# A change to a kernel

A Trainium2 kernel in raw Bass. Each change is traced through the code before it is run; then its result is given, and at the end why.

## The inputs

From the reference program:

~~~python
kernel_name = 'mk_decoder_preln_d2_seqx_r8_f08f6e'
~~~

The reference program's inputs, by name, type and shape:

~~~text
x: float32 [8, 128, 128]
ctx_768: float32 [8, 77, 96]
L0_attn_Wq: float32 [128, 1024]
L0_attn_Wkv: float32 [128, 2048]
L0_attn_Wo: float32 [1024, 128]
L0_attn_bo: float32 [128]
L0_attn_rel_emb: float32 [32, 16]
L0_xattn_Wq: float32 [128, 128]
L0_xattn_bq: float32 [128]
L0_xattn_Wk: float32 [96, 128]
L0_xattn_bk: float32 [128]
L0_xattn_Wv: float32 [96, 128]
L0_xattn_bv: float32 [128]
L0_xattn_Wo: float32 [128, 128]
L0_xattn_bo: float32 [128]
L0_ffn_gate_w: float32 [16, 128]
L0_ffn_expert_bias: float32 [16]
L0_ffn_w_gate: float32 [16, 128, 128]
L0_ffn_w_up: float32 [16, 128, 128]
L0_ffn_w_down: float32 [16, 128, 128]
L0_ffn_shared_gate_w: float32 [128, 128]
L0_ffn_shared_up_w: float32 [128, 128]
L0_ffn_shared_down_w: float32 [128, 128]
L1_attn_Wqkv: float32 [128, 384]
L1_attn_bqkv: float32 [384]
L1_attn_Wout: float32 [128, 128]
L1_attn_bout: float32 [128]
L1_attn_gamma: float32 [128]
L1_attn_beta: float32 [128]
L1_attn_W1: float32 [128, 512]
L1_attn_b1: float32 [512]
L1_attn_W2: float32 [512, 128]
L1_attn_b2: float32 [128]
L1_xattn_Wq: float32 [128, 128]
L1_xattn_bq: float32 [128]
L1_xattn_Wk: float32 [96, 128]
L1_xattn_bk: float32 [128]
L1_xattn_Wv: float32 [96, 128]
L1_xattn_bv: float32 [128]
L1_xattn_Wo: float32 [128, 128]
L1_xattn_bo: float32 [128]
L1_ffn_Wg: float32 [128, 8]
L1_ffn_W1: float32 [8, 128, 512]
L1_ffn_b1: float32 [8, 512]
L1_ffn_W2: float32 [8, 512, 128]
L1_ffn_b2: float32 [8, 128]
~~~

## The kernel

This version passes the check below. Parts that the changes do not touch are left out, as marked.

~~~python
from contextlib import ExitStack
import numpy as np
import concourse.bass as bass
from concourse import mybir
F32 = mybir.dt.float32
BF16 = mybir.dt.bfloat16
F32R = mybir.dt.float32r
ALU = mybir.AluOpType
ACT = mybir.ActivationFunctionType
AX = mybir.AxisListType.X
P = 128
B = 8
T = B * P
PAIRS = B // 2
PT2 = 2 * P
H = 16
DH0 = 64
DH = P // H
NKV = 77
CKV = 96
# ... lines 21 to 30 left out
NG = 4
# ... lines 32 to 38 left out
def shape_constants():
    head = np.arange(P) // DH
    head_of = (head[:, None] == np.arange(H)[None, :]).astype(np.float32)
    own = np.zeros((P, H), np.float32)
    for _, rows, h0, nh in BLOCKS:
        at = 0
        for h in range(h0, h0 + nh):
            n = P // STRIDES[h]
            own[at:at + n, h] = 1.0
            at += n
        assert at == rows
    rel = np.arange(P - 1, -P, -1)
    n = -rel
    ret = (n < 0).astype(np.int32) * 16
    n = np.abs(n)
    large = 8 + (np.log(np.maximum(n, 1).astype(np.float32) / np.float32(8))
                 / np.float32(np.log(16.0)) * np.float32(8)).astype(np.int32)
    bucket = ret + np.where(n < 8, n, np.minimum(large, 15))
    hot = (np.arange(32)[:, None] == bucket[None, :]).astype(np.float32)
    hot = np.concatenate([hot, np.zeros((32, 1), np.float32)], 1)
    pick = np.zeros((CKV, E0, P), np.float32)
    for e in range(E0):
        pick[[e, 32 + e, 64 + e], e, :] = 1.0
    earlier = (np.arange(P)[:, None] < np.arange(P)[None, :]).astype(np.float32)
    rank = np.broadcast_to(np.arange(E1, 0, -1, dtype=np.float32), (P, E1))
    in_group = (head[:, None] % HG == np.arange(HG)[None, :]).astype(np.float32)
    wide = np.concatenate([np.eye(P, dtype=np.float32), earlier, head_of, own, rank, in_group], 1)
    return np.ascontiguousarray(wide), hot, pick.reshape(CKV, E0 * P)
def program(nc, a, out, scratch, spread0, kstack):
    ctx = ExitStack()
    def tools(stack, tag):
        def sb(name, shape, dt=F32):
            return stack.enter_context(nc.sbuf_tensor(f"{tag}{name}", shape, dt))
        def ps(name, shape=(P, 512), dt=F32):
            return stack.enter_context(nc.psum_tensor(f"{tag}{name}", list(shape), dt))
        def sem(name):
            return stack.enter_context(nc.semaphore(f"{tag}{name}"))
        return sb, ps, sem
    sb, _, gsem = tools(ctx, "")
    x_all = sb("x_all", [P, B, P])
    xn_all = sb("xn_all", [P, B, P])
    xnT_all = sb("xnT_all", [P, T])
    consts = sb("consts", [P, 2 * P + 2 * H + E1 + HG])
    ident = consts[:, 0:P]
    earlier_f = consts[:, P:2 * P]
    head_of = consts[:, 2 * P:2 * P + H]
    own = consts[:, 2 * P + H:2 * P + 2 * H]
    rank = consts[:, 2 * P + 2 * H:2 * P + 2 * H + E1]
# ... lines 87 to 97 stand in the diff
    ones = sb("ones", [P, P], BF16)
    gate_w = sb("gate_w", [P, E0])
    ebias = sb("ebias", [P, E0])
    wg = sb("wg", [P, E1])
# ... lines 102 to 111 left out
    stats = sb("stats", [P, B, 6])
    stats_done, mv_done, rstd_done, normed, turn_done, copied = (
        gsem(s) for s in ("ln_stats", "ln_mv", "ln_rstd", "ln_normed", "ln_turned", "ln_copied"))
    norms = [0]
# ... lines 116 to 122 stand in the diff
            half = slice(HB * h, HB * h + HB)
            for b in range(HB * h, HB * h + HB):
                dve.bn_stats(stats[:, b, :], x_all[:, b, :]).then_inc(stats_done, 1)
            for b in range(HB * h, HB * h + HB):
# ... lines 127 to 129 left out
            dve.tensor_scalar(var[:, half], mv[:, half, 1], LN_EPS, None, ALU.add).then_inc(mv_done, 1)
        for b in range(B):
            dve.wait_ge(rstd_done, 2 * n + b // HB + 1)
            dve.tensor_scalar(xn_all[:, b, :], x_all[:, b, :], mv[:, b, 0:1], rstd[:, b:b + 1],
                              ALU.subtract, ALU.mult).then_inc(normed, 1)
    def norm_gpsimd(pool, n):
        for h in range(2):
            half = slice(HB * h, HB * h + HB)
            pool.wait_ge(mv_done, (B + 2) * n + (HB + 1) * (h + 1))
            pool.tensor_tensor(rstd[:, half], var[:, half], eps_pow[:, half], ALU.pow).then_inc(rstd_done, 1)
    def norm_tensor(pe, n, turned, half=None):
        for b in range(B) if half is None else range(HB * half, HB * half + HB):
            pe.wait_ge(normed, B * n + b + 1)
            pe.transpose(turned[b // 4][:, P * (b % 4):P * (b % 4) + P], xn_all[:, b, :], ident).then_inc(turn_done, 1)
    def norm_scalar(act, n, turned, half=None):
        for j in range(2) if half is None else (half,):
            act.wait_ge(turn_done, B * n + 4 * j + 4)
            act.activation(xnT_all[:, 512 * j:512 * j + 512], turned[j], ACT.Copy).then_inc(copied, 1)
    def layer_norm(tag, loads=None):
        with ExitStack() as st:
            _, ps, _ = tools(st, tag)
            turned = [ps(f"turned{j}")[:, :] for j in range(2)]
# ... lines 152 to 165 left out
            def _(pe):
                norm_tensor(pe, n, turned)
            @block.scalar
            def _(act):
                norm_scalar(act, n, turned)
    def setup_and_bias(bias0, w0):
        wq, wkv, wo = w0
        with ExitStack() as st:
# ... lines 174 to 183 left out
            ctxT = sb("ctxT", [CKV, B * NKV])
            wk = sb("wk", [CKV, 2, P])
            wv = sb("wv", [CKV, 2 * P])
# ... lines 187 to 195 left out
            def _(sp):
# ... lines 197 to 208 left out
                sp.dma_start(wq[:, :], a["L0_attn_Wq"]).then_inc(ld_w, 16)
                sp.dma_start(wkv[:, :], a["L0_attn_Wkv"]).then_inc(ld_w, 16)
                sp.dma_start(wo[:, :, :], a["L0_attn_Wo"].rearrange("(c p) n -> p c n", p=P)).then_inc(ld_rest, 16)
                n = 1
# ... lines 213 to 218 stand in the diff
                    sp.dma_start(rows[:, k, :], a[name].rearrange("(o n) -> o n", o=1).to_broadcast([P, P])).then_inc(ld_rest, 16)
                    n += 1
                sp.wait_ge(ld_x, 16)
                assert n == REST_LOADS
            @block.scalar
            def _(act):
# ... lines 225 to 229 left out
                act.dma_start(cols[:, :], a["cols"]).then_inc(ld_ctx, 16)
# ... lines 231 to 233 left out
                for l in range(2):
                    for j in range(2):
                        act.wait_ge(k_mm, 2 * l + j + 1)
                        act.activation(ctx_kT[l][:, 4 * j:4 * j + 4, :], p_k[2 * l + j][:, 0:4 * NKV], ACT.Identity,
                                       bias=cols[:, 3 * l + 1:3 * l + 2]).then_inc(k_out, 1)
# ... lines 239 to 241 left out
                norm_scalar(act, 0, [k[:, :] for k in p_k[2:4]])
            @block.tensor
            def _(pe):
# ... lines 245 to 257 left out
                norm_tensor(pe, 0, [k[:, :] for k in p_k[2:4]])
            @block.vector
            def _(dve):
# ... lines 261 to 265 left out
                for c in range(PAIRS):
                    dve.wait_ge(v_mm, 2 * c + 2)
                    for l in range(2):
                        src = p_v[c % 2][:, :, P * l:P * l + P].rearrange("p b (h d) -> p b h d", d=DH)
                        dve.tensor_tensor(vx[l][:, 2 * c:2 * c + 2, :, 0:DH], src,
                                          free(bv[l][:, :], [[0, 2], [DH, H], [1, DH]]), ALU.add).then_inc(v_out, 1)
# ... lines 272 to 277 left out
    def attention0(bias0, w0, setup_sems):
        wq, wkv, wo = w0
        SC = float(DH0) ** -0.5
        G = 2 * H // NG
        with ExitStack() as st:
# ... lines 283 to 301 left out
            sbk = [ps(f"score{j}", (P, NG, P)) for j in range(2)]
            tb = [ps(f"turn{j}", (P, NG, P)) for j in range(2)]
            ob = [ps(f"pv{j}", (P, NG, P)) for j in range(2)]
# ... lines 305 to 320 left out
            def _(pe):
                pe.wait_ge(ld_w, 32)
                def body(i, last):
# ... lines 324 to 340 left out
                    if i is None:
# ... lines 342 to 344 left out
                        pe.wait_ge(ld_rest, 16 * REST_LOADS)
# ... lines 346 to 390 left out
                    for t in range(4):
# ... lines 392 to 396 left out
                        for c in range(4):
                            at = P * (4 * half + c)
# ... lines 399 to 408 left out
            def _(act):
                def body(i, last):
                    def fill_out(k):
# ... lines 412 to 414 left out
                        if what == 0:
                            if hg >= 2:
                                act.wait_ge(S["scores_done"], G * i + 2 * hg - 2)
                            for half in range(2):
                                at = slice(64 * half, 64 * half + 64)
# ... lines 420 to 428 left out
                    if i is None:
                        act.activation(xs[:, :], xnT_all[:, 0:PT2], ACT.Copy).then_inc(S["xs_ready"], 1)
# ... lines 431 to 464 left out
            def _(dve):
# ... lines 466 to 468 left out
                with dve.Fori(0, PAIRS, 1) as i:
                    for n in range(G + 2):
                        if n < G:
# ... lines 472 to 476 left out
                            dve.scalar_tensor_tensor(out=s[k][:, :, :], in0=sbk[k][:, :, :], scalar=SC,
                                                     in1=bias0[:, NG * hg:NG * hg + NG, :], op0=ALU.mult,
                                                     op1=ALU.add).then_inc(S["biased"], 1)
# ... lines 480 to 482 left out
                            dve.tensor_tensor(s[k][:, :, :], s[k][:, :, :], free(m[:, k, :], [[1, NG], [0, P]]),
                                              ALU.subtract).then_inc(S["shifted"], 1)
                        if n >= 2:
# ... lines 486 to 488 left out
                            dve.reciprocal(r[:, g % 2, :], ob[g % 2][:, :, DH0]).then_inc(S["recip_done"], 1)
# ... lines 490 to 497 left out
                    dve.tensor_tensor(y[:, :, :], ob[0][:, 0:2, :], free(bo_a0, [[0, 2], [1, P]]),
                                      ALU.add).then_inc(S["y_free"], 1)
                    dve.wait_ge(S["y_free"], i + 2)
                    xp = x_all[:, bass.ds(2 * i, 2), :]
                    dve.tensor_tensor(xp, xp, y[:, :, :], ALU.add).then_inc(x_done, 1)
            @block.sync
            def _(sp):
# ... lines 505 to 513 left out
                def store_part(l, part, which):
                    for g in range(4):
                        sp.dma_start(kstack[l, :, 32 * part:32 * part + 32, g, :].rearrange("b r k -> r b k"),
# ... lines 517 to 531 left out
            def _(pool):
                pool.memset(one[:, :], 1.0).then_inc(S["one_set"], 1)
                pool.wait_ge(S["one_set"], 1)
                for l in range(2):
# ... lines 536 to 541 left out
                    pool.tensor_tensor(k_lo[:, :], whole, k_hi[:, :].bitcast(F32), ALU.subtract).then_inc(S["k_split"], 1)
# ... lines 543 to 545 left out
                    for which, (src, done) in enumerate(((k_hi, "blk_hi_done"), (k_lo, "blk_lo_done"))):
                        for b in range(B):
                            pool.tensor_tensor(blk[which][:, b, :].rearrange("p (h k) -> p h k", h=HG),
                                               free(src[:, NKV * b:NKV * b + NKV].bitcast(F32), [[0, HG], [1, NKV]]),
# ... lines 550 to 556 left out
                for e in range(E0 + 1):
                    hi, lo = (k[:, e, :, :].rearrange("p k m -> p (k m)") for k in (we_hi, we_lo))
                    pool.wait_ge(S[f"landed{e % 2}"], 16 * (e // 2 + 1))
                    pool.tensor_tensor(hi, raw[e % 2][:, :], free(one[:, :], [[0, 3 * P]]), ALU.mult).then_inc(we_split, 1)
                    pool.wait_ge(we_split, 2 * e + 1)
                    pool.tensor_tensor(lo, raw[e % 2][:, :], hi.bitcast(F32), ALU.subtract).then_inc(we_split, 1)
    def cross_attention(l, loads=None):
        SC = float(DH) ** -0.5
        STEPS = 2 * B
        SLOTS = B + 2
        KEYS = 4
# ... lines 568 to 574 stand in the diff
            p = [sb(f"p{j}", [P, 2, HG, NKV]) for j in range(2)]
            pT = [sb(f"pT{j}", [NKV, 2, HG * P]) for j in range(2)]
            m = [sb(f"m{j}", [P, 2, HG]) for j in range(2)]
            oS = [sb(f"oS{j}", [P, 4 * P]) for j in range(2)]
# ... lines 579 to 581 left out
            sbk = [ps(f"score{j}", (P, 2, 512)) for j in range(2)]
            tb = ps("turn", (P, 2, 512))
            ob = ps("pv", (P, 4 * P))
            bk = ps("back", (P, 4 * P))
            back = bk[:, :].rearrange("p (h c) -> p h c", c=32)
            norms[0] += 1
            norm = norms[0]
            turned = [tb[:, j, :] for j in range(2)]
            SPARE = HG * NKV
# ... lines 591 to 605 stand in the diff
            block = st.enter_context(nc.Block())
            def batch_at(n, lag):
                b, odd = divmod(n - lag, 2)
# ... lines 609 to 630 stand in the diff
                for b in range(KEYS, B):
                    sp.wait_ge(S["scores_done"], since["scores_done"] + 2 * (b - KEYS) + 2)
# ... lines 633 to 647 stand in the diff
                        if n >= STEPS:
                            pe.wait_ge(S["shifted"], since["shifted"] + STEPS)
                        else:
                            pe.wait_ge(S[bank_read], since[bank_read] + n - 1)
                        if b >= 1:
                            pe.wait_ge(S["x_out"], since["x_out"] + b)
                        pe.matmul(sbk[n % 2][:, 0, SPARE:SPARE + P], oT[b % 2][:, :], wox[l][:, :], start=True,
                                  stop=True).then_inc(S["y_done"], 1)
                    if n < STEPS:
                        b = n // 2
                        if n >= 2:
# ... lines 659 to 667 stand in the diff
                                           ks[b % KEYS][:, g, :], start=True, stop=True)
                        mm.then_inc(S["scores_done"], 1)
                    k, odd = divmod(n - 6, 2)
                    if not odd and 0 <= k < SLOTS:
                        if k < B:
                            pe.wait_ge(S["normed"], since["normed"] + k + 1)
                            mm = pe.transpose(bk[:, 0:P], o[k % 2][:, :], ident)
                        else:
                            pe.wait_ge(S["oT_out"], since["oT_out"] + B)
                            pe.wait_ge(S["xT_out"], since["xT_out"] + k - 2)
                        if k >= 2:
                            pe.wait_ge(S["xn_done"], since["xn_done"] + k - 1)
                            mm = pe.transpose(bk[:, P:2 * P], xn_all[:, k - 2, :], ident)
                        mm.then_inc(S["slot_done"], 1)
                    k = n - 2
                    if 0 <= k < STEPS:
# ... lines 684 to 687 left out
                        for u in range(2):
                            hg = 2 * (k % 2) + u
                            for j in range(HG):
                                mm = pe.matmul(ob[32 * j:32 * j + VW, P * hg:P * hg + P], vx[l][:, b, HG * hg + j, :],
# ... lines 692 to 703 left out
                    if b is not None:
# ... lines 705 to 707 left out
                        if b >= 3:
                            pe.wait_ge(S["xT_out"], since["xT_out"] + b - 2)
                        for hg in range(4):
                            mm = pe.transpose(bk[:, P * hg:P * hg + P], oS[b % 2][:, P * hg:P * hg + P], ident)
                        mm.then_inc(S["back_done"], 1)
# ... lines 713 to 722 stand in the diff
                    if not odd and 0 <= k < SLOTS:
                        act.wait_ge(S["slot_done"], since["slot_done"] + k + 1)
                        if k < B:
                            if k >= 2:
                                act.wait_ge(S["y_done"], since["y_done"] + k - 1)
                            act.activation(oT[k % 2][:, :], bk[:, 0:P], ACT.Copy).then_inc(S["oT_out"], 1)
                        if k >= 2:
                            act.activation(xnT_all[:, P * (k - 2):P * (k - 1)], bk[:, P:2 * P],
                                           ACT.Copy).then_inc(S["xT_out"], 1)
                    b = batch_at(n, 3)
                    if b is not None:
# ... lines 734 to 736 left out
                        act.activation(oS[b % 2][:, :], ob[:, :], ACT.Copy).then_inc(S["o_out"], 1)
# ... lines 738 to 746 left out
                            act.wait_ge(S["turn_done"], since["turn_done"] + n - 1)
                        act.activation(p[n % 2][:, :, :, :], s[n % 2][:, :, :, :], ACT.Exp,
                                       scale=SC).then_inc(S["exp_done"], 1)
# ... lines 750 to 763 stand in the diff
                        if n >= 2:
                            dve.wait_ge(S["exp_done"], since["exp_done"] + n - 1)
                        if l == 0:
# ... lines 767 to 771 left out
                    if b is not None:
                        dve.wait_ge(S["y_done"], since["y_done"] + b + 1)
                        dve.wait_ge(S["with_bias"], since["with_bias"] + 1)
                        dve.tensor_tensor(x_all[:, b, :], sbk[n % 2][:, 0, SPARE:SPARE + P], x_all[:, b, :],
                                          ALU.add).then_inc(S["x_out"], 1)
# ... lines 777 to 780 left out
                    if n < STEPS:
# ... lines 782 to 785 left out
                        else:
                            dve.wait_ge(S["max_done"], since["max_done"] + n + 1)
                            dve.tensor_tensor(s[n % 2][:, :, :, :], scores(n), maxima,
                                              ALU.subtract).then_inc(S["shifted"], 1)
                    if b is not None:
# ... lines 791 to 793 left out
                        dve.tensor_scalar(var[:, b:b + 1], mv[:, b, 1:2], LN_EPS, None,
                                          ALU.add).then_inc(S["var_done"], 1)
# ... lines 796 to 805 left out
            def _(pool):
                norm_gpsimd(pool, norm)
                pool.wait_ge(normed, B * (norm + 1))
                pool.tensor_tensor(x_all[:, :, :], x_all[:, :, :], free(bo, [[0, B], [1, P]]),
                                   ALU.add).then_inc(S["with_bias"], 1)
                for n in range(2 * B + 8):
                    maxima = free(m[n % 2][:, 0, 0:1], [[HG, 2], [1, HG], [0, NKV]])
                    if l == 0 and n < STEPS:
                        pool.wait_ge(S["max_done"], since["max_done"] + n + 1)
                        pool.tensor_tensor(s[n % 2][:, :, :, :], s[n % 2][:, :, :, :], maxima,
                                           ALU.subtract).then_inc(S["shifted"], 1)
                    b = batch_at(n, 8)
                    if b is not None:
# ... lines 819 to 822 left out
                        pool.tensor_scalar(xn_all[:, b, :], x_all[:, b, :], mv[:, b, 0:1], rstd[:, b:b + 1],
                                           ALU.subtract, ALU.mult).then_inc(S["xn_done"], 1)
# ... lines 825 to 845 left out
def split_weights(dve, comb, experts, parts, rest, split, before=0):
    left, n = comb, before
    for k in range(3):
        part = parts[:, :, 32 * k:32 * k + experts]
        dve.tensor_copy(part, left).then_inc(split, 1)
        n += 1
        dve.wait_ge(split, n)
        if k < 2:
            dve.tensor_tensor(rest[:, :, 0:experts], left, part, ALU.subtract).then_inc(split, 1)
# ... lines 855 to 857 left out
def mixture0(nc, tools, spread, x_all, xnT_all, consts, tables, w_hi, w_lo, w_split):
    ident = consts[:, 0:P]
    _, _, _, _, gate_w, ebias, _, _, _, routing = tables
    HALF = T // 2
    HB = B // 2
# ... lines 863 to 869 left out
    with ExitStack() as st:
        sb, ps, sem = tools(st, "e0_")
# ... lines 872 to 888 left out
        S = {n: sem(n) for n in names} | routing
# ... lines 890 to 893 left out
        def _(sp):
            for half in range(2):
                part = slice(HALF * half, HALF * half + HALF)
                sp.wait_ge(S["wT_ready"], half + 1)
                sp.dma_start(spread[:, part], wT[:, part]).then_inc(S["spread_out"], 16)
                sp.wait_ge(S["spread_out"], 16 * (half + 1))
                for u in range(N):
# ... lines 901 to 906 left out
                    sp.dma_start(c[k % NC][:, :], spread[e:e + 1, part].to_broadcast([P, HALF])).then_inc(
# ... lines 908 to 962 left out
        def _(act):
# ... lines 964 to 968 left out
            def combine_out(half):
                part = slice(HALF * half, HALF * half + HALF)
                act.wait_ge(S["wT_turned"], half + 1)
                act.activation(wT[:, part], rb[0:E0, :], ACT.Copy).then_inc(S["wT_ready"], 1)
# ... lines 973 to 977 left out
            for half in range(2):
                part = slice(HALF * half, HALF * half + HALF)
                act.activation(x_hi[:, part], xnT_all[:, part], ACT.Copy).then_inc(S["x_hi_done"], 1)
# ... lines 981 to 1006 left out
        def _(dve):
            for half in range(2):
                part = slice(HALF * half, HALF * half + HALF)
                dve.wait_ge(S["x_hi_done"], half + 1)
                dve.tensor_tensor(x_lo[:, part], xnT_all[:, part], x_hi[:, part].bitcast(F32),
                                  ALU.subtract).then_inc(S["x_lo_done"], 1)
# ... lines 1013 to 1018 left out
            def route(half):
                mine = range(HB * half, HB * half + HB)
                at = slice(HB * half, HB * half + HB)
# ... lines 1022 to 1042 left out
            def low_part(u):
# ... lines 1044 to 1046 left out
                dve.tensor_tensor(h_lo[u % 2][:, :], h[u % 2][:, :], h_hi[u % 2][:, :].bitcast(F32),
                                  ALU.subtract).then_inc(S["lo_done"], 1)
            def add_out(half):
                dve.wait_ge(S["turn_done"], half + 1)
                xp = x_all[:, HB * half:HB * half + HB, :]
                dve.tensor_tensor(xp, rb[:, :].rearrange("p (b d) -> p b d", d=P), xp, ALU.add).then_inc(S["added"], 1)
# ... lines 1053 to 1062 left out
def attention1(nc, a, tools, layer_norm, x_all, xn_all, xnT_all, consts, rows, cols, eps_pow):
# ... lines 1064 to 1069 left out
    SPLIT = 512
# ... lines 1071 to 1080 left out
    HB = B // 2
# ... lines 1082 to 1086 left out
    with ExitStack() as top:
        sb, _, top_sem = tools(top, "a1_")
# ... lines 1089 to 1094 left out
        qs = [sb(f"qs{j}", [P, P]) for j in range(2)]
# ... lines 1096 to 1121 left out
        with ExitStack() as st:
            _, ps, sem = tools(st, "b1_")
            sbk = [ps(f"score{j}") for j in range(4)]
            tb = [ps(f"turn{j}", (P, 4, P)) for j in range(2)]
            pv = [ps(f"pv{j}") for j in range(2)]
            ob = [k[:, 0:H * (DH + 1)].rearrange("p (h d) -> p h d", h=H) for k in pv]
# ... lines 1128 to 1141 left out
            def _(pe):
# ... lines 1143 to 1155 left out
                def body(i, first, steps):
                    last = isinstance(i, int) and i == PAIRS
                    for n in steps:
# ... lines 1159 to 1171 left out
                        if here(first, last, k):
# ... lines 1173 to 1178 left out
                            for j, (col, n_rows, _, _) in enumerate(GBLOCKS[g]):
                                at = col - SPLIT * g
# ... lines 1181 to 1219 left out
            def _(act):
                act.preload_act_table(ACT.Exp)
                for h in range(2):
# ... lines 1223 to 1226 left out
                    for k, j in enumerate((1, 0)):
                        act.wait_ge(S["qk_done"], 2 * h + k + 1)
                        act.activation((q, kk)[j][:, HT * h:HT * h + HT], sbk[2 * h + j][:, :], ACT.Identity,
                                       bias=cols[:, 6 + j:7 + j]).then_inc(S["qk_out"], 1)
# ... lines 1231 to 1260 left out
                for h in range(2):
                    act.wait_ge(S["oT_done"], HB * (h + 1))
                    act.activation(oT[:, HT * h:HT * h + HT], sbk[h][:, :], ACT.Identity,
                                   bias=cols[:, 8:9]).then_inc(S["oT_out"], 1)
                for h in range(2):
# ... lines 1266 to 1268 left out
                    for f in range(NF):
                        act.wait_ge(S["up_done"], NF * h + f + 1)
                        act.activation(rl[:, f, HT * h:HT * h + HT], sbk[f][:, :], ACT.Relu,
                                       bias=cols[:, 9 + f:10 + f]).then_inc(S["relu_done"], 1)
            @block.gpsimd
            def _(pool):
                pool.wait_ge(S["qk_out"], 4)
                with pool.Fori(0, B, 1) as b:
                    for h0, nh, stride, col in CLASSES:
                        keys = P // stride
# ... lines 1279 to 1287 left out
            def _(dve):
# ... lines 1289 to 1292 left out
                for h in range(2):
                    dve.wait_ge(S["v_done"], h + 1)
                    for r0, r1, h0, h1 in ((0, P, 0, 10), (0, 64, 10, 14), (64, 80, 14, 16)):
                        src = tb[h][r0:r1, :, DH * h0:DH * h1].rearrange("p b (h d) -> p b h d", d=DH)
# ... lines 1297 to 1299 left out
                def body(i, first, steps):
                    last = isinstance(i, int) and i == PAIRS
                    for n in steps:
                        if not last:
# ... lines 1304 to 1306 left out
                            for h0, nh, stride, col in GROUPS[g]:
                                keys, c0 = P // stride, col - SPLIT * g
# ... lines 1309 to 1313 left out
                            for k, (h0, nh, stride, col) in enumerate(GROUPS[g]):
                                keys, c0 = P // stride, col - SPLIT * g
# ... lines 1316 to 1321 left out
                        if g == 1 and here(first, last, b):
                            dve.wait_ge(S["pv_done"], NGP * i + 2 * b + 2)
                            dve.reciprocal(r[:, b % 2, :], ob[b % 2][:, :, DH]).then_inc(S["recip_done"], 1)
# ... lines 1325 to 1337 left out
                def norm(k, h):
# ... lines 1339 to 1341 left out
                    dve.tensor_scalar(var[:, HB * h:HB * h + HB], mv[:, HB * h:HB * h + HB, 1], LN_EPS, None,
                                      ALU.add).then_inc(S["var_ready"], 1)
# ... lines 1344 to 1353 left out
                for h in range(2):
                    norm(h, h)
                    dve.tensor_tensor(hs[h], ys[h], free(beta, [[0, HB], [1, P]]), ALU.add).then_inc(S["h_ready"], 1)
# ... lines 1357 to 1364 left out
def mixture1(nc, a, tools, cross_attention, x_all, xn_all, xnT_all, consts, tables):
    ident = consts[:, 0:P]
    rank = consts[:, 2 * P + 2 * H:2 * P + 2 * H + E1]
    pick, ident_bf, earlier, ones, _, _, wg, b2, x_done, routing = tables
    NF = FF // P
    with ExitStack() as top:
        sb, _, top_sem = tools(top, "m1_")
# ... lines 1372 to 1384 left out
        landed = [top_sem(f"landed{j}") for j in range(2)]
        b1_landed = [top_sem(f"b1_landed{j}") for j in range(2)]
        def load(sp, j, e):
            sp.dma_start(w1[j][:, :], a["L1_ffn_W1"][bass.ds(e, 1), :, :].rearrange(
                "o p m -> (o p) m")).then_inc(landed[j], 16)
            sp.dma_start(w2[j][:, :, :], a["L1_ffn_W2"][bass.ds(e, 1), :, :].rearrange(
                "o (f p) d -> (o p) f d", p=P)).then_inc(landed[j], 16)
# ... lines 1392 to 1399 left out
        HALF = T // 2
        with ExitStack() as st:
# ... lines 1402 to 1414 left out
            turned = cb[0][0:CKV, :].bitcast(BF16)
# ... lines 1416 to 1430 left out
            def _(pe):
# ... lines 1432 to 1435 left out
                def hidden(u, k, j, lot, first=False):
                    half = k % 2
                    part = slice(HALF * half, HALF * half + HALF)
                    if half == 0:
                        pe.wait_ge(S["w1_split"], 2 * (2 * lot + j + 1))
                    for f in range(NF):
                        if not first or k >= 1:
                            pe.wait_ge(S["gelu_done"], NF * (u - 1) + f + 1)
                        product(hb[f][:, :], w1_hi[j][:, P * f:P * f + P], w1_lo[j][:, P * f:P * f + P],
                                x_hi[:, part], x_lo[:, part]).then_inc(S["h_done"], 1)
# ... lines 1446 to 1508 left out
            def _(act):
                def gelus(u, k, j, lot, first=False):
# ... lines 1511 to 1517 left out
                    for f in range(NF + 1):
                        if f < NF:
                            act.wait_ge(S["h_done"], NF * u + f + 1)
                            act.activation(h[half][f], hb[f][:, :], ACT.Gelu,
                                           bias=b1[j][:, f:f + 1]).then_inc(S["gelu_done"], 1)
# ... lines 1523 to 1532 left out
                for k in range(2):
                    part = slice(HALF * k, HALF * k + HALF)
                    act.activation(x_hi[:, part], xnT_all[:, part], ACT.Copy).then_inc(S["x_hi_done"], 1)
# ... lines 1536 to 1541 left out
                act.activation(wT[:, :], turned, ACT.Copy).then_inc(S["wT_ready"], 1)
# ... lines 1543 to 1551 left out
            def _(pool):
# ... lines 1553 to 1556 left out
                def split(hi, lo, full, done, count):
                    pool.tensor_tensor(hi, full, free(one[:, :], [[0, FF]]), ALU.mult).then_inc(done, 1)
                    pool.wait_ge(done, 2 * count + 1)
                    pool.tensor_tensor(lo, full, hi.bitcast(F32), ALU.subtract).then_inc(done, 1)
                def split_expert(e, j, lot, first):
                    pool.wait_ge(landed[j], 32 * (lot + 1))
# ... lines 1563 to 1574 left out
            def _(dve):
                for k in range(2):
                    part = slice(HALF * k, HALF * k + HALF)
                    dve.wait_ge(S["x_hi_done"], k + 3)
                    dve.tensor_tensor(x_lo[:, part], xnT_all[:, part], x_hi[:, part].bitcast(F32),
                                      ALU.subtract).then_inc(S["x_lo_done"], 1)
# ... lines 1581 to 1599 left out
                dve.tensor_tensor(gates[:, :, :], logits[:, :, :], each(v1), ALU.subtract).then_inc(S["exp_ready"], 1)
# ... lines 1601 to 1626 left out
                done(dve.tensor_tensor(comb[:, :, :], comb[:, :, :], t2[:, :, :], ALU.add))
# ... lines 1628 to 1630 left out
                def unit(u, half, bias):
                    dve.wait_ge(S["y_done"], u + 1)
                    dve.wait_ge(S["c_out"], u + 1)
                    dve.scalar_tensor_tensor(out=t[half][:, :], in0=yb[half][:, :], scalar=bias, in1=cs[half][:, :],
                                             op0=ALU.add, op1=ALU.mult).then_inc(S["scaled"], 1)
                    dve.wait_ge(S["scaled"], u + 1)
                    dve.tensor_tensor(acc[:, half, :], acc[:, half, :], t[half][:, :], ALU.add).then_inc(S["added"], 1)
                def low_parts(u, half, first=False):
                    if not first:
                        dve.wait_ge(S["y_done"], u - 1)
                    for f in range(NF):
                        dve.wait_ge(S["hi_done"], NF * u + f + 1)
                        dve.tensor_tensor(h_lo[half][f][:, :], h[half][f], h_hi[half][f][:, :].bitcast(F32),
                                          ALU.subtract).then_inc(S["lo_done"], 1)
# ... lines 1645 to 1652 left out
                for half in range(2):
                    dve.wait_ge(S["turn_done"], half + 1)
                    xp = x_all[:, 4 * half:4 * half + 4, :]
                    dve.tensor_tensor(xp, hb[half][:, :].rearrange("p (b d) -> p b d", d=P), xp,
                                      ALU.add).then_inc(x_done, 1)
_PLAIN = ["x", "L0_attn_Wq", "L0_attn_Wkv", "L0_attn_Wo", "L0_attn_bo", "L0_attn_rel_emb", "L0_xattn_Wq",
# ... lines 1659 to 1662 left out
def kernel(**inputs):
    import concourse.bacc as _bacc
    from concourse.bass_utils import run_bass_kernel_spmd as _run
    g = {k: np.asarray(v) for k, v in inputs.items()}
    arrays = {n: np.ascontiguousarray(g[n]) for n in _PLAIN}
    arrays["ctxT"] = np.ascontiguousarray(g["ctx_768"].transpose(2, 0, 1).reshape(CKV, B * NKV))
    arrays["gate_wT"] = np.ascontiguousarray(g["L0_ffn_gate_w"].T)
    w = [np.concatenate([g["L0_ffn_" + n], g["L0_ffn_shared_" + s][None]]) for n, s in
         (("w_gate", "gate_w"), ("w_up", "up_w"), ("w_down", "down_w"))]
    arrays["experts0"] = np.ascontiguousarray(np.stack([x.transpose(0, 2, 1) for x in w], 2))
# ... lines 1673 to 1680 stand in the diff
         for n, v in arrays.items()}
    out = nc.dram_tensor("out_0", (B, P, P), F32, kind="ExternalOutput").ap()
    scratch = nc.dram_tensor("scratch", (H, 2 * P), F32, kind="Internal").ap()
    spread0 = nc.dram_tensor("spread0", (E0, T), F32, kind="Internal").ap()
    kstack = nc.dram_tensor("kstack", (2, B, CKV, 4, HG * NKV), F32, kind="Internal").ap()
    program(nc, a, out, scratch, spread0, kstack)
    r = _run(nc, [{"in_" + n: v for n, v in arrays.items()}], core_ids=[0])
    return r.results[0]["out_0"]
~~~

## The check

Each version is built for the chip and then run in the instruction-level simulator with its race detector on. The run must end, and the outputs must be finite and agree with the reference within bounds. A version can fail by a data race, a semaphore race, a deadlock, NaN or inf, wrong values, a read of memory that it has not written, or a refusal by the build. The simulator fills memory that was never written with NaN and refuses most reads of bytes that still belong to an earlier tile. The race detector takes semaphore waits and drains, with what follows from them, as order. Queue order serves between TensorE's matmuls and transposes, except in the row-tile case below; on another engine it does not order a compute instruction's write after an earlier compute instruction's read, whatever the distance. It also counts as data races, when nothing orders them, two engines on one PSUM bank and 32-partition quadrant, reads included; two matmuls from different row tiles of one tiling mode into one bank and quadrant; and two Pool instructions in which different Q7 cores both read or both write the same 16 partitions, the cores being counted from each operand's start partition. A wait on an engine's compute instruction covers its earlier compute instructions. Most reads of SBUF or PSUM bytes last written under another tensor's name are refused, padding included.

## Change 1, to the kernel above

~~~diff
--- before.py
+++ after.py
@@ -87,11 +87,12 @@
     head_in_group = consts[:, 2 * P + 2 * H + E1:]
     rows = sb("rows", [P, 8, P])
     bo_a0, bo_x0, bout_a1, b2_a1, gamma, beta, bo_x1 = (rows[:, k, :] for k in range(7))
-    cols = sb("cols", [P, 16])
+    cols = sb("cols", [P, 24])
     ctx_kT = [sb(f"ctx_kT{l}", [P, B, NKV]) for l in range(2)]
     vx = [sb(f"vx{l}", [NKV, B, H, VW]) for l in range(2)]
     wqx = [sb(f"wqx{l}", [P, P]) for l in range(2)]
     wox = [sb(f"wox{l}", [P, P]) for l in range(2)]
+    wq_three = [sb(f"wq_three{l}", [P, 4, CKV]) for l in range(2)]
     pick = sb("pick", [CKV, E0, P], BF16)
     ident_bf = sb("ident_bf", [P, P], BF16)
     earlier = sb("earlier", [P, P], BF16)
@@ -116,7 +117,7 @@
     xsem = {}
     ld_w = gsem("ld_w")
     ld_rest = gsem("ld_rest")
-    REST_LOADS = 12
+    REST_LOADS = 14
     HB = B // 2
     def norm_vector(dve, n):
         for h in range(2):
@@ -213,6 +214,8 @@
                 for l, tag in ((0, "L0_xattn_"), (1, "L1_xattn_")):
                     sp.dma_start(wqx[l][:, :], a[tag + "Wq"]).then_inc(ld_rest, 16)
                     sp.dma_start(wox[l][:, :], a[tag + "Wo"]).then_inc(ld_rest, 16)
+                    sp.dma_start(wq_three[l][:, :, :].rearrange("p g m -> p (g m)"), a[f"wq_three{l}"]).then_inc(ld_rest, 16)
+                    n += 1
                     n += 2
                 for k, name in enumerate(("L0_attn_bo", "L0_xattn_bo", "L1_attn_bout", "L1_attn_b2", "L1_attn_gamma",
                                           "L1_attn_beta", "L1_xattn_bo")):
@@ -568,7 +571,8 @@
         bo = (bo_x0, bo_x1)[l]
         with ExitStack() as st:
             sb, ps, sem = tools(st, f"x{l}_")
-            q_hi, q_lo = (sb(n, [P, T], F32R) for n in ("q_hi", "q_lo"))
+            LATER = T - PT2
+            q_hi, q_lo = (sb(n, [P, LATER], F32R) for n in ("q_hi", "q_lo"))
             qs = sb("qs", [CKV, 4, T], F32R)
             ks = [sb(f"ks{j}", [CKV, 4, HG * NKV], F32R) for j in range(KEYS)]
             s = [sb(f"s{j}", [P, 2, HG, NKV]) for j in range(2)]
@@ -591,15 +595,16 @@
             names = ("q_done", "q_out", "scores_done", "scores_read", "max_done", "shifted", "exp_done", "turn_done",
                      "turned_out", "pv_done", "o_out", "back_done", "recip_done", "normed", "slot_done", "oT_out",
                      "y_done", "with_bias", "x_out", "stats_done", "aggr_done", "var_done", "rstd_done", "xn_done",
-                     "xT_out", "pv_zeroed", "q_hi_out", "q_lo_out") + tuple(
-                         f"qs_landed{j}" for j in range(4)) + tuple(f"ks_landed{j}" for j in range(KEYS))
+                     "xT_out", "pv_zeroed", "q_hi_out", "q_lo_out", "first_done", "first_hi", "first_lo") + tuple(
+                         f"qs_landed{j}" for j in range(2)) + tuple(f"ks_landed{j}" for j in range(KEYS))
             if not xsem:
                 xsem.update({n: gsem("x_" + n) for n in names})
             S = xsem
             one_layer = {"q_done": 2, "q_hi_out": 2, "q_lo_out": 2, "with_bias": 1, "pv_zeroed": 1, "slot_done": SLOTS}
             one_layer |= {n: STEPS for n in ("scores_done", "scores_read", "max_done", "shifted", "exp_done",
                                              "turn_done", "turned_out", "pv_done")}
-            one_layer |= {f"qs_landed{j}": 16 * 6 for j in range(4)}
+            one_layer |= {n: 4 for n in ("first_done", "first_hi", "first_lo")}
+            one_layer |= {f"qs_landed{j}": 16 * 12 for j in range(2)}
             one_layer |= {f"ks_landed{j}": 16 * (B // KEYS) for j in range(KEYS)}
             since = {n: l * one_layer.get(n, B) for n in names}
             bank_read = "scores_read" if l == 0 else "shifted"
@@ -609,22 +614,29 @@
                 return b if not odd and 0 <= b < B else None
             def scores(n):
                 return sbk[n % 2][:, :, 0:HG * NKV].rearrange("p u (h k) -> p u h k", h=HG)
+            def later_part(j):
+                at = slice(0, PT2) if j == 0 else slice(PT2, LATER)
+                return at, slice(at.start + PT2, at.stop + PT2)
+            def first_bank(g):
+                return sbk[g // 2][0:CKV, 0, PT2 * (g % 2):PT2 * (g % 2) + PT2]
+            def later_bank(j):
+                return bk[:, 0:PT2] if j == 0 else ob[:, :]
             @block.sync
             def _(sp):
                 def keys(b):
                     sp.dma_start(ks[b % KEYS][:, :, :].bitcast(F32), kstack[l, b]).then_inc(S[f"ks_landed{b % KEYS}"], 16)
                 keys(0)
+                keys(1)
                 for j in range(2):
-                    half = slice(512 * j, 512 * j + 512)
-                    for pair in range(2):
-                        landed = S[f"qs_landed{2 * j + pair}"]
-                        for part, (src, out) in enumerate(((q_hi, "q_hi_out"), (q_hi, "q_hi_out"), (q_lo, "q_lo_out"))):
-                            sp.wait_ge(S[out], since[out] + j + 1)
-                            for g in (2 * pair, 2 * pair + 1):
-                                sp.dma_start(qs[32 * part:32 * part + 32, g, half].bitcast(F32),
-                                             src[32 * g:32 * g + 32, half].bitcast(F32)).then_inc(landed, 16)
+                    at, to = later_part(j)
+                    landed = S[f"qs_landed{j}"]
+                    for part, (src, out) in enumerate(((q_hi, "q_hi_out"), (q_hi, "q_hi_out"), (q_lo, "q_lo_out"))):
+                        sp.wait_ge(S[out], since[out] + j + 1)
+                        for g in range(4):
+                            sp.dma_start(qs[32 * part:32 * part + 32, g, to].bitcast(F32),
+                                         src[32 * g:32 * g + 32, at].bitcast(F32)).then_inc(landed, 16)
                     if j == 0:
-                        for b in range(1, KEYS):
+                        for b in range(2, KEYS):
                             keys(b)
                 if loads is not None:
                     loads(sp)
@@ -633,15 +645,32 @@
                     keys(b)
             @block.tensor
             def _(pe):
-                for j in range(2):
-                    norm_tensor(pe, norm, turned, half=j)
-                    pe.wait_ge(copied, 2 * norm + j + 1)
-                    pe.matmul(sbk[j][:, 0, :], wqx[l][:, :], xnT_all[:, 512 * j:512 * j + 512], start=True,
+                def first(g):
+                    pe.matmul(first_bank(g), wq_three[l][:, g, :], xnT_all[:, 0:PT2], start=True,
+                              stop=True).then_inc(S["first_done"], 1)
+                def later(j):
+                    _, to = later_part(j)
+                    pe.matmul(later_bank(j), wqx[l][:, :], xnT_all[:, to], start=True,
                               stop=True).then_inc(S["q_done"], 1)
-                pe.wait_ge(S["q_hi_out"], since["q_hi_out"] + 2)
-                pe.wait_ge(S["q_lo_out"], since["q_lo_out"] + 2)
-                pe.wait_ge(S["pv_zeroed"], since["pv_zeroed"] + 1)
+                norm_tensor(pe, norm, turned, half=0)
+                pe.wait_ge(copied, 2 * norm + 1)
+                first(0)
+                first(1)
+                norm_tensor(pe, norm, turned, half=1)
                 for n in range(2 * SLOTS + 5):
+                    if n == 1:
+                        first(2)
+                        first(3)
+                        later(0)
+                        pe.wait_ge(copied, 2 * norm + 2)
+                        later(1)
+                    if n == 2:
+                        pe.wait_ge(S["pv_zeroed"], since["pv_zeroed"] + 1)
+                    if n < 2:
+                        pe.wait_ge(S["first_lo"], since["first_lo"] + 2 * n + 2)
+                    if n in (4, 8):
+                        landed = f"qs_landed{n // 4 - 1}"
+                        pe.wait_ge(S[landed], since[landed] + 16 * 12)
                     b = batch_at(n, 7)
                     if b is not None:
                         pe.wait_ge(S["oT_out"], since["oT_out"] + b + 1)
@@ -659,9 +688,6 @@
                             pe.wait_ge(S[bank_read], since[bank_read] + n - 1)
                         if n % 2 == 0:
                             pe.wait_ge(S[f"ks_landed{b % KEYS}"], since[f"ks_landed{b % KEYS}"] + 16 * (b // KEYS + 1))
-                        if b % 4 == 0:
-                            landed = f"qs_landed{2 * (b // 4) + n % 2}"
-                            pe.wait_ge(S[landed], since[landed] + 16 * 6)
                         for u in range(2):
                             g = 2 * (n % 2) + u
                             mm = pe.matmul(sbk[n % 2][:, u, 0:HG * NKV], qs[:, g, P * b:P * b + P],
@@ -713,10 +739,20 @@
             @block.scalar
             def _(act):
                 act.preload_act_table(ACT.Exp)
+                def first_high(g):
+                    act.wait_ge(S["first_done"], since["first_done"] + g + 1)
+                    act.activation(qs[:, g, 0:PT2], first_bank(g), ACT.Identity,
+                                   bias=cols[0:CKV, 16 + 4 * l + g:17 + 4 * l + g]).then_inc(S["first_hi"], 1)
+                norm_scalar(act, norm, turned, half=0)
+                first_high(0)
+                first_high(1)
+                norm_scalar(act, norm, turned, half=1)
+                first_high(2)
+                first_high(3)
                 for j in range(2):
-                    norm_scalar(act, norm, turned, half=j)
+                    at, _ = later_part(j)
                     act.wait_ge(S["q_done"], since["q_done"] + j + 1)
-                    act.activation(q_hi[:, 512 * j:512 * j + 512], sbk[j][:, 0, :], ACT.Identity,
+                    act.activation(q_hi[:, at], later_bank(j), ACT.Identity,
                                    bias=cols[:, 3 * l:3 * l + 1]).then_inc(S["q_hi_out"], 1)
                 for n in range(2 * SLOTS + 5):
                     k, odd = divmod(n - 6, 2)
@@ -750,14 +786,29 @@
             @block.vector
             def _(dve):
                 norm_vector(dve, norm)
-                dve.memset(ob[:, :], 0.0).then_inc(S["pv_zeroed"], 1)
-                for j in range(2):
-                    half = slice(512 * j, 512 * j + 512)
+                def first_low(g):
+                    low = slice(64, CKV)
+                    dve.wait_ge(S["first_hi"], since["first_hi"] + g + 1)
+                    dve.scalar_tensor_tensor(out=qs[low, g, 0:PT2], in0=first_bank(g)[low, :],
+                                             scalar=cols[low, 16 + 4 * l + g:17 + 4 * l + g],
+                                             in1=qs[low, g, 0:PT2].bitcast(F32), op0=ALU.add,
+                                             op1=ALU.subtract).then_inc(S["first_lo"], 1)
+                def later_low(j):
+                    at, _ = later_part(j)
                     dve.wait_ge(S["q_hi_out"], since["q_hi_out"] + j + 1)
-                    dve.scalar_tensor_tensor(out=q_lo[:, half], in0=sbk[j][:, 0, :], scalar=cols[:, 3 * l:3 * l + 1],
-                                             in1=q_hi[:, half].bitcast(F32), op0=ALU.add,
+                    dve.scalar_tensor_tensor(out=q_lo[:, at], in0=later_bank(j), scalar=cols[:, 3 * l:3 * l + 1],
+                                             in1=q_hi[:, at].bitcast(F32), op0=ALU.add,
                                              op1=ALU.subtract).then_inc(S["q_lo_out"], 1)
+                first_low(0)
+                first_low(1)
                 for n in range(2 * B + 8):
+                    if n == 1:
+                        first_low(2)
+                        first_low(3)
+                        for j in range(2):
+                            later_low(j)
+                        dve.wait_ge(S["q_lo_out"], since["q_lo_out"] + 2)
+                        dve.memset(ob[:, :], 0.0).then_inc(S["pv_zeroed"], 1)
                     maxima = free(m[n % 2][:, 0, 0:1], [[HG, 2], [1, HG], [0, NKV]])
                     if n < STEPS:
                         dve.wait_ge(S["scores_done"], since["scores_done"] + n + 1)
@@ -1673,8 +1724,14 @@
     arrays["b1_1"] = np.ascontiguousarray(g["L1_ffn_b1"].reshape(E1, FF // P, P).transpose(0, 2, 1))
     names = ("L0_xattn_bq", "L0_xattn_bk", "L0_xattn_bv", "L1_xattn_bq", "L1_xattn_bk", "L1_xattn_bv")
     pad = np.zeros((3, P), np.float32)
+    three = np.zeros((8, P), np.float32)
+    for l, n in enumerate(("L0_xattn_bq", "L1_xattn_bq")):
+        three[4 * l:4 * l + 4, 0:CKV] = np.tile(g[n].reshape(4, 1, 32), (1, 3, 1)).reshape(4, CKV)
     arrays["cols"] = np.ascontiguousarray(np.concatenate(
-        [np.stack([g[n] for n in names]), g["L1_attn_bqkv"].reshape(3, P), g["L1_attn_b1"].reshape(4, P), pad]).T)
+        [np.stack([g[n] for n in names]), g["L1_attn_bqkv"].reshape(3, P), g["L1_attn_b1"].reshape(4, P), pad, three]).T)
+    for l in range(2):
+        wq = g[f"L{l}_xattn_Wq"].reshape(P, 4, 1, 32)
+        arrays[f"wq_three{l}"] = np.ascontiguousarray(np.tile(wq, (1, 1, 3, 1)).reshape(P, 4 * CKV))
     arrays["consts"], arrays["hot"], arrays["pick"] = shape_constants()
     nc = _bacc.Bacc("TRN2", target_bir_lowering=False, num_devices=1)
     a = {n: nc.dram_tensor("in_" + n, v.shape, mybir.dt.from_np(v.dtype), kind="ExternalInput").ap()
~~~

### Trace

**1. The hunks in order.**
- H1: `cols` grows from [P,16] to [P,24]; new SBUF `wq_three[l]` [P,4,96].
- H2: `REST_LOADS` goes from 12 to 14.
- H3: one more DMA per layer into `wq_three[l]` on `ld_rest`, with `n += 1`.
- H4: `q_hi`, `q_lo` shrink to [P,768].
- H5: new semaphores `first_done`, `first_hi`, `first_lo` (4 per layer); two `qs_landed` at 192 per layer.
- H6: `first_bank(g)` is `sbk[g//2][0:96, 0, 256*(g%2):+256]`; `later_bank(0)` is `bk[:,0:256]`, `later_bank(1)` is `ob`. SP copies tokens 256..1023 into `qs`.
- H7: PE gains `first(g)` and `later(j)`; the waits `q_hi_out +2` and `q_lo_out +2` go; `pv_zeroed` moves to n=2; `first_lo` waits at n=0,1; `qs_landed` waits at n=4,8.
- H8: the old `qs_landed` wait goes.
- H9: ScalarE gains `first_high(g)`, which reads `first_bank(g)` and writes `qs[:, g, 0:256]`; `q_hi` reads `later_bank(j)`.
- H10: VectorE gains `first_low`, `later_low`; the memset of `ob` moves to n=1.
- H11: the host builds `three` and `wq_three{l}`.

**2. Load count.** `n = 1`, two layers add 3 each (7), seven `rows` names add 7, giving 14, equal to `REST_LOADS`. PE executes `pe.wait_ge(ld_rest, 16 * REST_LOADS)` in `attention0`, which is 224, the full count, so `wq_three` has landed before PE's later reads.

**3. Host shapes.** The passing `cols` has 6+3+4+3 = 16 rows; `three` adds 8, giving 24. The largest column is 16+4+3 = 23. The tile of `wq` [128,4,1,32] by 3 gives [128,384], matching 4×96. Partitions 0..63 of `qs` receive hi twice, and `first_low` overwrites 64..95 with (psum+bias)−hi, the same hi, hi, lo order as SP's parts.

**4. Banks.** Each `sbk[j]` is (P,2,512) fp32, two banks, and `[:, 0, :]` is its first bank. So `first_bank(0)` (columns 0..255) and `first_bank(1)` (256..511) share bank 0 of `sbk[0]`; g=2 and g=3 share bank 0 of `sbk[1]`. All four cover partitions 0..95, quadrants 0 to 2.

**5. Does PE's `first(1)` meet ScalarE's `first_high(0)`?** PE issues:
`pe.wait_ge(copied, 2 * norm + 1)`, `first(0)`, `first(1)`.
No wait stands between the two matmuls. `first(0)` raises `first_done` to since+1, `first(1)` to since+2. `first_high(0)` executes `act.wait_ge(S["first_done"], since["first_done"] + g + 1)`, which is since+1, and then reads `sbk[0][0:96, 0, 0:256]`. That wait covers `first(0)` and PE's earlier instructions, not `first(1)`, which writes `sbk[0][0:96, 0, 256:512]`. PE has no wait on `first_hi` before `first(1)`. ScalarE's other prior wait, `turn_done` at `B * n + 4` in `norm_scalar`, covers only transposes issued before `first(0)`. The Trainium skill, page "PSUM — Partial Sum Buffer", states that two engines on one bank and quadrant collide even at disjoint columns, and that PSUM is to be guarded by bank and quadrant, not by address. A TensorE write and a ScalarE read in bank 0 of `sbk[0]`, quadrants 0 to 2, are unordered on every schedule.

**6. ScalarE against VectorE in the same bank.** `first_low(0)` waits for `first_hi` since+1 and reads `first_bank(0)[64:96]`, quadrant 2. `first_high(1)` waits only for `first_done` since+2 and reads columns 256..511 of that bank on partitions 0..95. Neither waits for the other, and the check counts two engines' reads in one bank and quadrant. `first_low(0)` is also unordered with `first(1)`. This is a second conflict of the same kind.

**7. The pair g=2,3.** At n=1 PE issues `first(2)`, `first(3)` back to back; `first_high(2)` waits for since+3 while `first(3)` signals since+4. The patterns of steps 5 and 6 repeat on `sbk[1]`. In layer 1 the thresholds shift by since = 4, the gaps unchanged.

**8. Scores overwriting the first banks.** At n=0 PE waits for `first_lo` since+2, at n=1 for since+4. `first_low(1)` follows `first_hi` since+2, so both engines' reads of `sbk[0]` precede the score matmul at n=0; since+4 does the same for `sbk[1]` at n=1. These waits also order the writes to `qs[:, g, 0:256]` before the reads: n=0 uses g=0,1 and n=1 uses g=2,3. At n=2,3 (b=1, columns 128..255) they still hold.

**9. `qs_landed` thresholds.** Each j issues 3×4 = 12 DMAs, 192 in all, and PE waits for the full 192. j=0 fills tokens 256..511 (b=2,3), first read at n=4, which waits for `qs_landed0`. j=1 fills 512..1023, first read at n=8 (b=4), which waits for `qs_landed1`; n=15 (b=7) reads 896..1023. With the full count no early completion can meet the wait. `keys(1)` moves forward and `range(2, KEYS)` follows, so each slot keeps two loads per layer.

**10. `later(j)` operands and banks.** `later(0)` has 256 columns into `bk`, reading `xnT_all[:, 256:512]`, covered by `copied` 2·norm+1. `later(1)` has 512 columns into `ob`, one bank, after `copied` 2·norm+2. ScalarE reads after `q_done`, VectorE after `q_hi_out`; the banks differ. The memset follows `q_lo_out` since+2, and PE waits for `pv_zeroed` at n=2, which replaces both removed waits: later PE writes to `ob` and `bk` follow all these reads. The first trip that writes `bk` depends on a lag in left-out lines 692 to 703. The previous users of these banks are ordered in left-out lines too.

**11. Deadlock.** PE at n=0 needs `first_lo` +2, which needs `first_hi` +2, which needs `first_done` +2, all issued before. `norm_scalar` half 1 needs `turn_done` from transposes issued before the loop. At n=1 `first(2)`, `first(3)` precede `copied` 2·norm+2 and `first_lo` +4. VectorE's trip n=0 needs `scores_done` +1 from PE's n=0; its waits in left-out lines 767 to 785 are not printed. `pv_zeroed` needs `later(1)`, issued at PE's n=1. The printed waits form no cycle.

**12. Legality and space.** `first_low` takes one PSUM tensor input, and its SBUF input, pointer scalar and output all start at partition 64. The stationary operand is [128,96] and the output 96×256 fp32, within a bank. SBUF gains 3072+32 bytes per partition and loses 2048 in `q_hi`/`q_lo`; the total cannot be formed from the printed lines. PSUM allocation is unchanged.

**13. Forecast.** Counts, shapes, values and waits on `qs` close. The bank conflict of step 5, `first(1)` writing bank 0 of `sbk[0]` unordered with `first_high(0)` reading it, is present on every schedule and comes first, in layer 0's cross attention; steps 6 and 7 follow. The run is expected to fail with a data race.

Verdict before the run: it fails with a data race (chance of passing: 6 in 100).

### Result

The version failed with a data race.

~~~text
PsumBankConflict: PSUM bank conflict (core 0): Activation READ(x0_score0) and the earlier PE WRITE(x0_score0) both use PSUM bank 0, partitions 0-31, and nothing orders them: the earlier instruction is PE instruction #635 and engine Activation is only synchronized with PE instructions through #634.
Prior Instruction I-1382 :  PE Matmult out=[dt.float32@x0_score0_set+256:[[1024, 96], [1, 256]]] in=[dt.float32@xnT_all_set:[[1024, 128], [1, 256]], dt.float32@wq_three0_set+96:[[384, 128], [1, 96]]] start_tensor_calc=True stop_tensor_calc=True tile_size=(128, 128) tile_position=(0, 0)  update:S[x_first_done]++1
Current Instruction I-1890 : ACT Activation wait:S[x_first_done]>=1 out=[dt.float32r@x0_qs_set:[[4096, 96], [1, 256]]] in=[dt.float32@x0_score0_set:[[1024, 96], [1, 256]], dt.float32@cols_set+16:[[24, 96], [1, 1]], 1, 0] func=ActivationFunctionType.Identity  update:S[x_first_hi]++1
~~~

## Trying a fix

Step 5 found this fault. PE #635 is `first(1)` (output `x0_score0_set+256`), while I-1890 is `first_high(0)`, whose `x_first_done>=1` covers PE only through #634. A repair must separate these accesses; `sbk[g // 2]` has an unused second bank for odd `g`, which also cures steps 6 and 7.

~~~diff
--- before.py
+++ after.py
@@ -619,5 +619,5 @@
                 return at, slice(at.start + PT2, at.stop + PT2)
             def first_bank(g):
-                return sbk[g // 2][0:CKV, 0, PT2 * (g % 2):PT2 * (g % 2) + PT2]
+                return sbk[g // 2][0:CKV, g % 2, 0:PT2]
             def later_bank(j):
                 return bk[:, 0:PT2] if j == 0 else ob[:, :]
~~~

Each first product then has its own bank. `first_done` orders ScalarE after its matmul, and `first_hi` orders VectorE after ScalarE. The scores write both banks of `sbk[0]` after `first_lo` +2 and of `sbk[1]` after +4, so those writes stay covered. No count, space or value changes. The remaining risk is a second fault in left-out lines, or in the moved memset and the later products, which the first stop hid. Chance of passing: 87 in 100.

The patched version passed the check.

The pass confirms that one bank per `first` product removes the reported conflict and those of steps 6 and 7, and that no fault the check detects lay behind them; the patched version was not run on a chip. The patch cures the fault. It adds no wait and gives up no overlap and no part of the change. The second bank is unused only until the scores write it, after the `first_lo` waits. No run tested the other hunks alone.

## Why change 1 failed

The rule that decides the case comes from the Trainium skill, page "PSUM — Partial Sum Buffer": two engines on one bank and 32-partition quadrant at the same time collide even at disjoint columns, so the guard goes by bank and quadrant, not address. Before the change each `sbk[j][:, 0, :]` took one matmul, read after `q_done` and then `q_hi_out`. On a chip, overlapping accesses would raise `PSUM_COLLISION`, status 1004, and colliding readers would mostly get wrong data.

The trace in hindsight. Step 5 decided it, with the bank layout of step 4. The second fault, of step 6, and the repeat for g=2,3 in step 7 were not reported, since the run stopped at the first conflict; the patched version has neither. Steps 10, 11 and 12 rested partly on left-out lines: earlier users of `bk` and `ob`, VectorE's waits, the SBUF total. The patched version differs only in `first_bank`, so its pass settles those doubts for the check.

To carry over. When a change packs several matmul outputs into one PSUM tensor, work out the bank and quadrants of each slice, then test that every matmul into a bank and quadrant is ordered either before or after each read of it by another engine, and that two engines' reads of it are ordered with each other; disjoint columns give no protection, while a different bank or a different quadrant does.
